# First-half normalisation scales spread by TensorE instead of through DRAM, with second-half masks, hidden casts and router low rows moved off VectorE

A Trainium2 kernel in raw Bass, reviewed for correctness before it was run.

## The reference

~~~python
import numpy as np
import jax
import jax.numpy as jnp
def _softmax(x, axis=-1):
    return jax.nn.softmax(x, axis=axis)
def _gelu(x):
    return jax.nn.gelu(x, approximate=True)
def _silu(x):
    return jax.nn.silu(x)
def _sigmoid(x):
    return jax.nn.sigmoid(x)
def _layernorm(x, axis=-1, eps=1e-05):
    m = jnp.mean(x, axis=axis, keepdims=True)
    v = jnp.var(x, axis=axis, keepdims=True)
    return (x - m) / jnp.sqrt(v + eps)
def _scatter_add(tgt, idx, src, axis=0):
    return tgt.at[idx].add(src)
def _segment_sum(src, seg, n):
    return jax.ops.segment_sum(src, seg, n)
kernel_name = 'mk_xattn_ffn_d1_seqx_r8_74f95d'
def setup_inputs(seed: int=0):
    np.random.seed(seed)
    _w = jnp.asarray
    def _rec_inputs():
        import jax
        import jax.numpy as jnp
        _rk = jax.random.key(seed)
        x = -0.000125 + 0.9999 * jax.random.normal(jax.random.fold_in(_rk, 1), (4, 256, 256), jnp.float32)
        _lenS = 256 - jax.random.randint(jax.random.fold_in(_rk, 7), (4,), 0, max(1, 256 // 4) + 1, jnp.int32)
        _lenS2 = 256 - jax.random.randint(jax.random.fold_in(_rk, 8), (4,), 0, max(1, 256 // 4) + 1, jnp.int32)
        itok_BxS_13_99985 = jax.random.randint(jax.random.fold_in(_rk, 11), (4, 256), 13, 99986, jnp.int32)
        _ctx_2048P = jax.random.normal(jax.random.fold_in(_rk, 12), (4, 16, 256), jnp.float32)
        _ctx_2048c = jax.random.dirichlet(jax.random.fold_in(_rk, 512), 0.3 * jnp.ones((16,), jnp.float32), (4, 256))
        _ctx_2048t = jnp.einsum('bsk,bkd->bsd', _ctx_2048c, _ctx_2048P)
        _ctx_2048t = _ctx_2048t * jax.lax.rsqrt(jnp.mean(jnp.square(_ctx_2048t)) + 1e-12) * 0.953939
        ctx_2048 = 6.82029e-06 + 0.0200006 * (_ctx_2048t + 0.3 * jax.random.normal(jax.random.fold_in(_rk, 612), (4, 256, 256), jnp.float32))
        return (x, itok_BxS_13_99985, ctx_2048)
    x, itok_BxS_13_99985, ctx_2048 = _rec_inputs()
    def _L0_xattn_setup():
        import jax, jax.numpy as jnp
        import numpy as np
        B, S, D = (4, 512, 256)
        E = 4
        F = 1024 // E
        VOCAB = 12500
        key = jax.random.key(seed)
        k1, k2, k3, k4, k5 = jax.random.split(key, 5)
        hidden_states = jax.random.normal(k1, (B, S, D), dtype=jnp.float32)
        token_ids = jax.random.randint(k2, (B, S), 0, VOCAB, dtype=jnp.int64)
        Wg = jax.random.normal(k3, (E, F, D), dtype=jnp.float32) * 0.02
        Wu = jax.random.normal(k4, (E, F, D), dtype=jnp.float32) * 0.02
        Wd = jax.random.normal(k5, (E, D, F), dtype=jnp.float32) * 0.02
        return {'hidden_states': hidden_states, 'token_ids': token_ids, 'Wg': Wg, 'Wu': Wu, 'Wd': Wd}
    _L0_xattn_all = _L0_xattn_setup()
    _L0_xattn_in = {k: v for k, v in _L0_xattn_all.items() if k in ()}
    del _L0_xattn_all
    def _L0_ffn_setup():
        import jax, jax.numpy as jnp
        import numpy as np
        TOP_K = 4
        ROUTED_SCALE = 1.0
        NORM_TOPK = True
        B, S, H = (1, 256, 256)
        E, I = (16, 96)
        IS = 96
        key = jax.random.key(seed)
        ks = jax.random.split(key, 8)
        s = 0.02
        return {'hidden_states': jax.random.normal(ks[0], (B, S, H), jnp.float32), 'router_w': jax.random.normal(ks[1], (E, H), jnp.float32) * s, 'e_bias': jax.random.normal(ks[2], (E,), jnp.float32) * s, 'gate_up_proj': jax.random.normal(ks[3], (E, 2 * I, H), jnp.float32) * s, 'down_proj': jax.random.normal(ks[4], (E, H, I), jnp.float32) * s, 'shared_gate_w': jax.random.normal(ks[5], (IS, H), jnp.float32) * s, 'shared_up_w': jax.random.normal(ks[6], (IS, H), jnp.float32) * s, 'shared_down_w': jax.random.normal(ks[7], (H, IS), jnp.float32) * s}
    _L0_ffn_all = _L0_ffn_setup()
    _L0_ffn_in = {k: v for k, v in _L0_ffn_all.items() if k in ('router_w', 'e_bias', 'gate_up_proj', 'down_proj', 'shared_gate_w', 'shared_up_w', 'shared_down_w')}
    del _L0_ffn_all
    return {'x': x, 'itok_BxS_13_99985': itok_BxS_13_99985, 'ctx_2048': ctx_2048, 'L0_ffn_router_w': _L0_ffn_in['router_w'], 'L0_ffn_e_bias': _L0_ffn_in['e_bias'], 'L0_ffn_gate_up_proj': _L0_ffn_in['gate_up_proj'], 'L0_ffn_down_proj': _L0_ffn_in['down_proj'], 'L0_ffn_shared_gate_w': _L0_ffn_in['shared_gate_w'], 'L0_ffn_shared_up_w': _L0_ffn_in['shared_up_w'], 'L0_ffn_shared_down_w': _L0_ffn_in['shared_down_w']}
def reference(x, itok_BxS_13_99985, ctx_2048, L0_ffn_router_w, L0_ffn_e_bias, L0_ffn_gate_up_proj, L0_ffn_down_proj, L0_ffn_shared_gate_w, L0_ffn_shared_up_w, L0_ffn_shared_down_w):
    import jax
    import jax.numpy as jnp
    def _L0_xattn_ref(hidden_states, token_ids, Wg, Wu, Wd):
        import jax, jax.numpy as jnp
        import numpy as np
        B, S, D = (4, 512, 256)
        E = 4
        F = 1024 // E
        VOCAB = 12500
        tokens_per_expert = VOCAB // E
        tid = jnp.clip(token_ids, 0, VOCAB - 1)
        expert_ids = jnp.minimum(tid // tokens_per_expert, E - 1)
        out = jnp.zeros_like(hidden_states)
        for e in range(E):
            g = jax.nn.silu(jnp.einsum('bsd,fd->bsf', hidden_states, Wg[e]))
            u = jnp.einsum('bsd,fd->bsf', hidden_states, Wu[e])
            y = jnp.einsum('bsf,df->bsd', g * u, Wd[e])
            out = jnp.where((expert_ids == e)[..., None], y, out)
        return out
    def _L0_ffn_ref(hidden_states, router_w, e_bias, gate_up_proj, down_proj, shared_gate_w, shared_up_w, shared_down_w):
        import jax, jax.numpy as jnp
        import numpy as np
        TOP_K = 4
        ROUTED_SCALE = 1.0
        NORM_TOPK = True
        B, S, H = (1, 256, 256)
        E, I = (16, 96)
        IS = 96
        orig_shape = hidden_states.shape
        x = hidden_states.reshape(-1, orig_shape[-1])
        T = x.shape[0]
        scores = jax.nn.sigmoid(x @ router_w.T)
        _, topk_idx = jax.lax.top_k(scores + e_bias[None, :], TOP_K)
        topk_w = jnp.take_along_axis(scores, topk_idx, axis=1)
        if NORM_TOPK:
            topk_w = topk_w / (topk_w.sum(axis=-1, keepdims=True) + 1e-20)
        topk_w = topk_w * ROUTED_SCALE
        combine = jnp.zeros((T, E), x.dtype).at[jnp.arange(T)[:, None], topk_idx].add(topk_w)
        def step(acc, xs):
            gu_w, d_w, c = xs
            gu = x @ gu_w.T
            g, u = jnp.split(gu, 2, axis=1)
            y = jax.nn.silu(g) * u @ d_w.T
            return (acc + c[:, None] * y, None)
        routed, _ = jax.lax.scan(step, jnp.zeros_like(x), (gate_up_proj, down_proj, combine.T))
        shared = jax.nn.silu(x @ shared_gate_w.T) * (x @ shared_up_w.T) @ shared_down_w.T
        return (routed + shared).reshape(orig_shape)
    x = x + _L0_xattn_ref(_layernorm(x, axis=-1), itok_BxS_13_99985, ctx_2048, ctx_2048, ctx_2048)
    x = x + _L0_ffn_ref(_layernorm(x, axis=-1), L0_ffn_router_w, L0_ffn_e_bias, L0_ffn_gate_up_proj, L0_ffn_down_proj, L0_ffn_shared_gate_w, L0_ffn_shared_up_w, L0_ffn_shared_down_w)
    return x
_drawn_inputs = setup_inputs
def setup_inputs(seed=0):
    import zlib
    import numpy as np
    out = dict(_drawn_inputs(seed))
    spreads = {}
    factors = {'L0_ffn_router_w': 8.0,
     'L0_ffn_e_bias': 8.0,
     'L0_ffn_gate_up_proj': 8.0,
     'L0_ffn_down_proj': 8.0,
     'L0_ffn_shared_gate_w': 5.543,
     'L0_ffn_shared_up_w': 5.477,
     'L0_ffn_shared_down_w': 5.479}
    for name, (base, spread) in spreads.items():
        noise = np.random.default_rng([zlib.crc32(name.encode()), seed]).standard_normal(out[name].shape)
        drawn = base * np.exp(spread * noise) if base else spread * noise
        out[name] = jnp.asarray(drawn.astype(out[name].dtype))
    for name, factor in factors.items():
        out[name] = (out[name] * factor).astype(out[name].dtype)
    return out
~~~

## The kernel before

This version passed the check below.

Parts that the change does not touch are left out, as marked.

~~~python
from contextlib import ExitStack
import concourse.bass as bass
from concourse import mybir
F32 = mybir.dt.float32
F32R = mybir.dt.float32r
I32 = mybir.dt.int32
U8 = mybir.dt.uint8
BF16 = mybir.dt.bfloat16
ALU = mybir.AluOpType
ACT = mybir.ActivationFunctionType
AX = mybir.AxisListType
P = 128
TOKENS = 1024
D = 256
KC = D // P
HALF = 512
HALVES = TOKENS // HALF
TT = HALF // P
E1 = 4
VOCAB = 12500
PER_EXPERT = VOCAB // E1
EPS = 1e-5
E2 = 16
TOP = 4
I = 96
CH = E2 * I // P
ITEMS = CH + 1
RW = I
SHK = P + I
SH = KC * SHK
CW = 2 * KC * P
GU = SH + CH * CW
WARM_UP = 8
LAG = 2
SENTINEL = -3.0e38
MARK = 3.0e38
STAGE = 1024
SLOTS = 4
LANES = 32
X1_AT = 2
SPREADS = 4
PAIR = TT // 2 * D
RING = HALVES * KC
NORMS = 2 * HALVES
BY_VECTOR = ((0, 2), (0, 2), (0, 1), (0, 2))
# ... lines 46 to 52 left out
def build(nc, first_d, x_d, xt_d, ids_d, ctx_d, bias_d, gu_d, wd0_d, wd_d, out_d):
# ... lines 54 to 56 left out
    with ExitStack() as ctx:
        def sb(name, shape, dt=F32):
            return ctx.enter_context(nc.sbuf_tensor(name, shape, dt))
        def sem(name):
            return ctx.enter_context(nc.semaphore(name))
        first = sb("first", [P, P + HALVES * TT * D])
        consts_sb = first[:, 0:P]
        x = first[:, P:].rearrange("p (t d) -> p t d", d=D)
        xt = sb("xt", [P, KC, TOKENS])
        stage = sb("stage", [P, SLOTS, STAGE])
        ctx_hi = sb("ctx_hi", [P, E1, KC, D], F32R)
        ctx_lo = sb("ctx_lo", [P, E1, KC, D], F32R)
        gu_hi = sb("gu_hi", [P, GU], F32R)
        gu_lo = sb("gu_lo", [P, GU], F32R)
        wd_hi = sb("wd_hi", [P, ITEMS, D], F32R)
        wd_lo = sb("wd_lo", [P, ITEMS, D], F32R)
        rstd_all = sb("rstd_all", [P, HALF])
        minus_mean = sb("minus_mean", [P, TT])
        rstd_d = nc.dram_tensor("rstd_d", (TT, P), F32, kind="Internal").ap()
        warm = sb("warm", [P, HALF], BF16)
        ids = sb("ids", [P, TOKENS], I32)
        beyond = sb("beyond", [P, E1 - 1, TOKENS], U8)
        stats = sb("stats", [P, TT, 6])
        meanvar = sb("meanvar", [P, NORMS, TT, 2])
        vareps = sb("vareps", [P, NORMS, TT])
        rstd = sb("rstd", [P, NORMS, TT])
        shift = sb("shift", [P, NORMS, TT])
        power = sb("power", [P, TT])
        xn = sb("xn", [P, TT, D])
        xn_hi = sb("xn_hi", [P, HALVES, KC, HALF], F32R)
        xn_lo = sb("xn_lo", [P, HALVES, KC, HALF], F32R)
# ... lines 88 to 106 left out
        comb_d = nc.dram_tensor("comb_d", (HALVES, LANES, HALF), F32, kind="Internal").ap()
        bank = [ctx.enter_context(nc.psum_tensor(f"bank{n}", [P, HALF], F32)) for n in range(8)]
        work = bank[0:4]
        first_ring = bank[0:2] + bank[6:8] + bank[2:4]
        acc = bank[6:8]
        x_in = [sem(f"x_in{n}") for n in range(3)]
        slot_in = [sem(f"slot_in{s}") for s in range(SLOTS)]
        ids_in, xt_in, bias_in = sem("ids_in"), sem("xt_in"), sem("bias_in")
        out_written = sem("out_written")
        w_hi, w_lo = sem("w_hi"), sem("w_lo")
        consts, warm_set = sem("consts"), sem("warm_set")
        spread_in = [sem(f"spread_in{s}") for s in range(SPREADS)]
        rows_out, rows_turned = [sem(f"rows_out{h}") for h in range(HALVES)], sem("rows_turned")
        comb_zero, x1_copied = sem("comb_zero"), sem("x1_copied")
        dstep, astep = sem("dstep"), sem("astep")
        rstd_out, rstd_in, z_scaled = sem("rstd_out"), sem("rstd_in"), sem("z_scaled")
        varied, powered, shifted = sem("varied"), sem("powered"), sem("shifted")
        normed_v, normed_a = sem("normed_v"), sem("normed_a")
        side_done = sem("side_done")
        xhi_done, xlo_done = sem("xhi_done"), sem("xlo_done")
        z_done, z_first, z_silu, h1_done = sem("z_done"), sem("z_first"), sem("z_silu"), sem("h1_done")
        h1_high = sem("h1_high")
        z_picked = sem("z_picked")
        x1_done = sem("x1_done")
        rw_done, logits_done, logit_summed, scored = sem("rw_done"), sem("logits_done"), sem("logit_summed"), sem("scored")
        gate_done, up_done, silu_done, prod_done = sem("gate_done"), sem("up_done"), sem("silu_done"), sem("prod_done")
        hid_done, hhi_done, hlo_done, down_done = sem("hid_done"), sem("hhi_done"), sem("hlo_done"), sem("down_done")
        acc_done, out_ready = sem("acc_done"), sem("out_ready")
        early = 8
        items = [(0, c) for c in range(early + 1)] + [(1, 0)]
        items += [(0, c) for c in range(early + 1, ITEMS)] + [(1, c) for c in range(1, ITEMS)]
        N = len(items)
        place = {item: g for g, item in enumerate(items)}
        side_order = [("n1", 0, 0, 4), ("n1", 0, 1, 5), ("n1", 1, 0, 4), ("n1", 1, 1, 5),
                      ("x1", 0, 0, 4), ("x1", 0, 1, 5), ("n2", 0, 0, 4), ("n2", 0, 1, 5)]
        for g in range(1, N):
            if g == X1_AT:
                side_order += [("x1", 1, 0, 5), ("x1", 1, 1, 4)]
            if g == place[1, 0] - 2:
                side_order += [("n2", 1, 0, 4), ("n2", 1, 1, 5)]
        side_at = {u[:3]: n for n, u in enumerate(side_order)}
        def wait_side_read(eng, b, n):
            before = [u for u in side_order[:n] if u[3] == b]
            if not before:
                return
            what, h, k, _ = before[-1]
            if what in ("n1", "n2"):
                count = (HALVES * KC if what == "n2" else 0) + h * KC + k + 1
                eng.wait_ge(xhi_done, max(count, KC))
                eng.wait_ge(xlo_done, count)
            elif h == 0:
                eng.wait_ge(normed_v, (HALVES + 1) * TT // 2)
                eng.wait_ge(normed_a, (HALVES + 1) * TT // 2)
            else:
                eng.wait_ge(x1_copied, k + 1)
        ring_order = [("z", n, e) for n in range(7) for e in range(E1)]
        ring_order += [("gate", 0, 0), ("up", 0, 0)] + [("z", 7, e) for e in range(E1)]
        ring_at = {u: n for n, u in enumerate(ring_order)}
        def ring_bank(what, n, e):
            return first_ring[ring_at[what, n, e] % len(first_ring)]
        def wait_ring_read(eng, what, n, e):
            at = ring_at[what, n, e] - len(first_ring)
            if at < 0:
                return
            what, n, e = ring_order[at]
            if what == "z" and e == 0:
                eng.wait_ge(z_first, n + 1)
            elif what == "z":
                eng.wait_ge(z_picked, n * (E1 - 1) + e)
        def side_bank(what, h, c):
            return bank[side_order[side_at[what, h, c]][3]]
        def widths(c):
# ... lines 179 to 242 left out
        def tile_to_norm(n, t):
# ... lines 244 to 246 left out
            return side_bank("x1", 0, t // (TT // KC))[:, at:at + D]
        def wait_normed(eng, n, t):
            mine = t in BY_VECTOR[n]
            before = sum((u in BY_VECTOR[n]) == mine for u in range(t))
            eng.wait_ge(normed_v if mine else normed_a, n * TT // 2 + before + 1)
        block = ctx.enter_context(nc.Block())
        @block.sync
        def _(sp):
            def load_piece(n):
                if n >= SLOTS:
                    sp.wait_ge(w_hi, n - SLOTS + 1)
                    sp.wait_ge(w_lo, n - SLOTS + 1)
                dram, st, _, _ = piece_aps(n)
                sp.dma_start(st, dram).then_inc(slot_in[n % SLOTS], 16)
            sp.dma_start(first[:, 0:P + PAIR], first_d).then_inc(x_in[0], 16)
            sp.dma_start(first[:, P + PAIR:P + 2 * PAIR], x_d[:, 0:PAIR]).then_inc(x_in[1], 16)
            load_piece(0)
            for n in range(1, SLOTS):
                load_piece(n)
            sp.dma_start(first[:, P + 2 * PAIR:], x_d[:, PAIR:]).then_inc(x_in[2], 16)
            sp.dma_start(ids[:], ids_d.partition_broadcast(P)).then_inc(ids_in, 16)
            sp.wait_ge(powered, 1)
            sp.dma_start(rstd_d.rearrange("t c -> c t"), rstd[:, 0], allow_slow_non_contiguous=True).then_inc(rstd_out, 16)
            sp.wait_ge(rstd_out, 16)
            sp.dma_start(rstd_all[:], rstd_d.rearrange("t c -> (t c)").partition_broadcast(P)).then_inc(rstd_in, 16)
            sp.wait_ge(rstd_in, 16)
            sp.dma_start(xt[:], xt_d).then_inc(xt_in, 16)
            sp.dma_start(bias[:], bias_d.partition_broadcast(P)).then_inc(bias_in, 16)
            for n in range(SLOTS, len(pieces) - 2):
                load_piece(n)
            def write_output(h):
                for n, (k, t) in enumerate(outs(h)):
                    sp.wait_ge(out_ready, h * KC + n + 1)
                    s = slice(h * HALF + t.start, h * HALF + t.stop)
                    sp.dma_start(out_d[:, k, s], xt[:, k, s]).then_inc(out_written, 16)
            def write_rows(h):
                sp.wait_ge(rows_turned, h + 1)
                sp.dma_start(comb_d[h].rearrange("e (q c) -> q e c", c=P), comb_row[:, h]).then_inc(rows_out[h], 16)
                sp.wait_ge(rows_out[h], 16)
            def spread_rows(g):
                h, c = items[g]
                n = by_dma(g)
                if n >= SPREADS:
                    sp.wait_ge(prod_done, n - SPREADS + 1)
                for first, last, e in parts_of_chunk(c):
                    sp.dma_start(spread(n)[first:last],
                                 comb_d[h, e].partition_broadcast(last - first)).then_inc(spread_in[n % SPREADS], 16)
            write_rows(0)
            for g in range(1, N):
# ... lines 296 to 303 left out
            write_output(1)
            sp.wait_ge(out_written, 16 * sum(len(outs(h)) for h in range(HALVES)))
        @block.gpsimd
        def _(pool):
            nc.gpsimd.memset(warm[:], 0.0).then_inc(warm_set, 1)
            nc.gpsimd.memset(power[:], -0.5).then_inc(consts, 1)
            nc.gpsimd.memset(biased[:, :, E2:], SENTINEL).then_inc(consts, 1)
            pool.wait_ge(consts, 2)
            def low_part(n):
                pool.wait_ge(w_hi, n + 1)
                pool.wait_ge(slot_in[n % SLOTS], 16 * (n // SLOTS + 1))
                _, st, hi, lo = piece_aps(n)
                if pieces[n][2] < STAGE:
                    nc.gpsimd.tensor_tensor(lo, st, hi.bitcast(F32), ALU.subtract).then_inc(w_lo, 1)
                    return
                for part in range(2):
                    s = slice(part * STAGE // 2, (part + 1) * STAGE // 2)
                    ins = nc.gpsimd.tensor_tensor(lo[:, s], st[:, s], hi[:, s].bitcast(F32), ALU.subtract)
                ins.then_inc(w_lo, 1)
            def rstd_of(n):
                pool.wait_ge(varied, n + 1)
                nc.gpsimd.tensor_tensor(rstd[:, n], vareps[:, n], power[:], ALU.pow).then_inc(powered, 1)
            nc.gpsimd.memset(comb[:], 0.0).then_inc(comb_zero, 1)
            low_part(0)
            low_part(1)
            rstd_of(0)
            low_part(2)
            low_part(3)
            rstd_of(1)
            for n in range(E1, early_pieces):
                low_part(n)
            rstd_of(2)
            low_part(early_pieces)
            low_part(early_pieces + 1)
            rstd_of(3)
            for n in range(early_pieces + 2, len(pieces)):
                low_part(n)
        @block.scalar
        def _(act):
            def high_part(n):
                act.wait_ge(slot_in[n % SLOTS], 16 * (n // SLOTS + 1))
                _, st, hi, _ = piece_aps(n)
                nc.scalar.activation(hi, st, ACT.Copy).then_inc(w_hi, 1)
            def x_high(what, h, k):
                act.wait_ge(side_done, side_at[what, h, k] + 1)
                if what == "n2":
                    act.wait_ge(z_done, (mixed[1, h, KC - 1] + 1) * E1)
                nc.scalar.activation(xn_hi[:, h, k], side_bank(what, h, k)[:], ACT.Copy).then_inc(xhi_done, 1)
            def first_z(n):
                act.wait_ge(z_done, n * E1 + 1)
                if n >= 2:
                    wait_mixed(act, n - 2)
                nc.scalar.activation(prod[:, n % 2], ring_bank("z", n, 0)[:], ACT.Copy).then_inc(z_first, 1)
            def centre(t):
                act.wait_ge(x_in[t // (TT // 2)], 16)
                nc.scalar.activation(xn[:, t], x[:, t], ACT.Copy, scale=-1.0 / D,
                                     accum_out=minus_mean[:, t:t + 1]).then_inc(astep, 1)
                act.wait_ge(astep, t // 2 + 1)
                nc.scalar.activation(xn[:, t], x[:, t], ACT.Identity, bias=minus_mean[:, t:t + 1]).then_inc(normed_a, 1)
            def apply_norm(n):
                act.wait_ge(shifted, n)
                what, hh = [("n1", 0), ("n1", 1), ("n2", 0)][n - 1]
                act.wait_ge(side_done, side_at[what, hh, 1] + 1)
                for t in range(TT):
                    if t not in BY_VECTOR[n]:
                        nc.scalar.activation(xn[:, t], tile_to_norm(n, t), ACT.Identity, bias=shift[:, n, t:t + 1],
                                             scale=rstd[:, n, t:t + 1]).then_inc(normed_a, 1)
            def silu_z(n):
                if mixes[n][1] == 0:
                    act.wait_ge(z_scaled, n + 1)
                else:
                    act.wait_ge(z_picked, (n + 1) * (E1 - 1))
                if n >= 2:
                    wait_mixed(act, n - 2)
                nc.scalar.activation(act_sb[:, n % 2], prod[:, n % 2], ACT.Silu).then_inc(z_silu, 1)
            def score(h):
                nc.scalar.preload_act_table(ACT.Sigmoid)
                act.wait_ge(logit_summed, h + 1)
                nc.scalar.activation(scores[:], logit[:], ACT.Sigmoid).then_inc(scored, 1)
                nc.scalar.preload_act_table(ACT.Silu)
            def copy_x1(h):
                act.wait_ge(normed_v, HALVES * TT // 2)
                for pair in range(KC):
                    act.wait_ge(side_done, side_at["x1", h, pair] + 1)
                    at = h * TT + pair * (TT // KC)
                    nc.scalar.activation(x[:, at:at + TT // KC].rearrange("p t d -> p (t d)"),
                                         side_bank("x1", h, pair)[:], ACT.Copy).then_inc(x1_copied, 1)
            def router_logits(h):
                act.wait_ge(gate_done, place[h, 0] + 1)
                if h:
                    act.wait_ge(logit_summed, h)
                for q in range(TT):
                    ins = nc.scalar.activation(logits[q * LANES:(q + 1) * LANES, :],
                                               gate_bank(place[h, 0])[RW:, q * P:(q + 1) * P], ACT.Copy)
                ins.then_inc(logits_done, 1)
            def silu_gate(g):
                w = widths(items[g][1])
                act.wait_ge(gate_done, g + 1)
                if g >= 2:
                    act.wait_ge(hid_done, g - 1)
                else:
                    act.wait_ge(h1_done, HALVES * KC)
                nc.scalar.activation(act_sb[0:w, g % 2], gate_bank(g)[0:w, :], ACT.Silu).then_inc(silu_done, 1)
            def hid_high(g):
                w = widths(items[g][1])
                act.wait_ge(hid_done, g + 1)
                if g in former:
                    wait_down(act, former[g])
                elif g < RING:
                    act.wait_ge(z_done, (mixed[2, g // KC, KC - 1] + 1) * E1)
                nc.scalar.activation(h_hi[0:w, slot[g]], hid[0:w, g % 2], ACT.Copy).then_inc(hhi_done, 1)
            nc.scalar.preload_act_table(ACT.Silu)
            centre(1)
            centre(3)
            high_part(0)
            x_high("n1", 0, 0)
            high_part(1)
            high_part(2)
            high_part(3)
            first_z(0)
            apply_norm(1)
            first_z(1)
            x_high("n1", 1, 0)
            x_high("n1", 1, 1)
            silu_z(0)
            silu_z(1)
            first_z(2)
            silu_z(2)
            first_z(3)
            high_part(4)
            high_part(5)
            high_part(6)
            first_z(4)
            high_part(7)
            high_part(8)
            first_z(5)
            silu_z(5)
            apply_norm(2)
            x_high("n2", 0, 0)
            x_high("n2", 0, 1)
            first_z(6)
            router_logits(0)
            score(0)
            silu_gate(0)
            first_z(7)
            hid_high(0)
            late_pieces = {1: 9, 2: 10, 3: 11, 5: 12, 6: 13, 7: 14}
            for g in range(1, N):
# ... lines 452 to 467 left out
        def _(dve):
            steps = [0]
            def step(ins):
                steps[0] += 1
                ins.then_inc(dstep, 1)
                return steps[0]
            def tile_stats(n, t):
# ... lines 475 to 485 left out
            def centre(t):
                dve.wait_ge(x_in[t // (TT // 2)], 16)
                tile_stats(0, t)
                dve.wait_ge(dstep, steps[0])
                step(nc.vector.bn_aggr(meanvar[:, 0, t], stats[:, t]))
                dve.wait_ge(dstep, steps[0])
                nc.vector.tensor_scalar(xn[:, t], x[:, t], meanvar[:, 0, t, 0:1], None, ALU.subtract).then_inc(normed_v, 1)
            def scale(n):
                dve.wait_ge(rstd_in, 16)
                dve.wait_ge(z_picked, (n + 1) * (E1 - 1))
                nc.vector.tensor_tensor(prod[:, n % 2], prod[:, n % 2], rstd_all[:], ALU.mult).then_inc(z_scaled, 1)
            def layer_norm_apply(n):
                dve.wait_ge(powered, n + 1)
                nc.vector.scalar_tensor_tensor(out=shift[:, n], in0=meanvar[:, n, :, 0], scalar=-1.0, in1=rstd[:, n],
                                               op0=ALU.mult, op1=ALU.mult).then_inc(shifted, 1)
                what, hh = [("n1", 0), ("n1", 1), ("n2", 0)][n - 1]
                dve.wait_ge(side_done, side_at[what, hh, 1] + 1)
                for t in range(TT):
                    if t in BY_VECTOR[n]:
                        nc.vector.tensor_scalar(xn[:, t], tile_to_norm(n, t), meanvar[:, n, t, 0:1], rstd[:, n, t:t + 1],
                                                ALU.subtract, ALU.mult).then_inc(normed_v, 1)
            def x_low(what, h, k):
                n = (HALVES * KC if what == "n2" else 0) + h * KC + k
                dve.wait_ge(xhi_done, max(n + 1, KC))
                dve.wait_ge(side_done, side_at[what, h, k] + 1)
                nc.vector.tensor_tensor(xn_lo[:, h, k], side_bank(what, h, k)[:], xn_hi[:, h, k].bitcast(F32),
                                        ALU.subtract).then_inc(xlo_done, 1)
            def thresholds(h, experts=range(1, E1)):
                dve.wait_ge(ids_in, 16)
                for e in experts:
                    last = step(nc.vector.tensor_scalar(beyond[:, e - 1, h * HALF:(h + 1) * HALF],
                                                        ids[:, h * HALF:(h + 1) * HALF],
                                                        float(e * PER_EXPERT), None, ALU.is_ge))
                return last
            def pick(n, masked, experts=range(1, E1)):
                h = mixes[n][1]
                dve.wait_ge(z_first, n + 1)
                dve.wait_ge(dstep, masked)
                for e in experts:
                    dve.wait_ge(z_done, n * E1 + e + 1)
                    if e > 1:
                        dve.wait_ge(z_picked, n * (E1 - 1) + e - 1)
                    nc.vector.copy_predicated(prod[:, n % 2], beyond[:, e - 1, h * HALF:(h + 1) * HALF],
                                              ring_bank("z", n, e)[:]).then_inc(z_picked, 1)
            def hidden_1(n):
                _, h, m = mixes[n]
                b = h * KC + m
                dve.wait_ge(z_silu, b + 1)
                last = step(nc.vector.tensor_tensor(hid[:, b % 2], act_sb[:, n % 2], prod[:, n % 2], ALU.mult))
                dve.wait_ge(dstep, last)
                nc.vector.tensor_scalar(h_hi[:, b], hid[:, b % 2], 1.0, None, ALU.mult).then_inc(h1_high, 1)
                dve.wait_ge(h1_high, b + 1)
                nc.vector.tensor_tensor(h_lo[:, b], hid[:, b % 2], h_hi[:, b].bitcast(F32),
                                        ALU.subtract).then_inc(h1_done, 1)
            def add_block_1(n):
                _, h, m = mixes[n]
                dve.wait_ge(xt_in, 16)
                dve.wait_ge(z_picked, (n + 1) * (E1 - 1))
                o = xt[:, m, h * HALF:(h + 1) * HALF]
                nc.vector.tensor_tensor(o, prod[:, n % 2], o, ALU.add).then_inc(x1_done, 1)
            def router_low_rows():
                n = gu_piece(0)
                dve.wait_ge(w_hi, n + 1)
                dve.wait_ge(w_lo, n + 1)
                hi, lo = (w[:, 0:SH].rearrange("p (k c) -> p k c", k=KC) for w in (gu_hi, gu_lo))
                nc.vector.tensor_copy(hi[:, :, RW + E2:RW + 2 * E2], lo[:, :, RW:RW + E2].bitcast(F32)).then_inc(rw_done, 1)
            def turn_logits(h):
                dve.wait_ge(logits_done, h + 1)
                step(nc.vector.transpose(turned[:].rearrange("p t r -> p (t r)"), logits[:]))
                dve.wait_ge(dstep, steps[0])
                if h:
                    dve.wait_ge(scored, h)
                nc.vector.tensor_tensor(logit[:], turned[:, :, 0:E2], turned[:, :, E2:], ALU.add).then_inc(logit_summed, 1)
            def mark_best(h):
                dve.wait_ge(scored, h + 1)
                dve.wait_ge(consts, 2)
                dve.wait_ge(bias_in, 16)
                last = step(nc.vector.tensor_tensor(
                    biased[:, :, 0:E2], scores[:], bias[:].unsqueeze(1).to_broadcast([P, TT, E2]), ALU.add))
                dve.wait_ge(dstep, last)
                for t in range(TT):
                    last = step(nc.vector.max(best[:, t], biased[:, t, 0:E2]))
                dve.wait_ge(dstep, last)
                last = step(nc.vector.memset(best[:, :, TOP:], SENTINEL))
                dve.wait_ge(dstep, last)
                for t in range(TT):
                    last = step(nc.vector.match_replace(marked[:, t], best[:, t], biased[:, t], MARK))
                return last
            def normalise_scores(h, marks):
                dve.wait_ge(dstep, marks)
                last = step(nc.vector.scalar_tensor_tensor(out=weight[:], in0=marked[:, :, 0:E2], scalar=MARK, in1=scores[:],
                                                           op0=ALU.is_equal, op1=ALU.mult))
                dve.wait_ge(dstep, last)
                last = step(nc.vector.tensor_reduce(wsum[:], weight[:], AX.X, ALU.add))
                dve.wait_ge(dstep, last)
                last = step(nc.vector.tensor_scalar(wsume[:], wsum[:], 1e-20, None, ALU.add))
                dve.wait_ge(dstep, last)
                last = step(nc.vector.reciprocal(winv[:], wsume[:]))
                dve.wait_ge(dstep, last)
                dve.wait_ge(comb_zero, 1)
                last = step(nc.vector.tensor_tensor(comb[:, :, 0:E2], weight[:], winv[:].unsqueeze(2).to_broadcast([P, TT, E2]), ALU.mult))
                dve.wait_ge(dstep, last)
                nc.vector.transpose(comb_row[:, h], comb[:].rearrange("p t r -> p (t r)")).then_inc(rows_turned, 1)
            def product(g):
# ... lines 590 to 597 left out
                if g < 2:
                    dve.wait_ge(x1_done, HALVES * KC)
                nc.vector.tensor_tensor(prod[:, g % 2], act_sb[:, g % 2], rows, ALU.mult).then_inc(prod_done, 1)
            def hidden_2(g):
                w = widths(items[g][1])
# ... lines 603 to 609 left out
                src = (act_sb if items[g][1] == 0 else prod)[0:w, g % 2]
                nc.vector.tensor_tensor(hid[0:w, g % 2], src, up_bank(g)[0:w, :], ALU.mult).then_inc(hid_done, 1)
            def hid_low(g):
                w = widths(items[g][1])
# ... lines 614 to 622 left out
            centre(2)
            tile_stats(0, 1)
            dve.wait_ge(side_done, side_at["n1", 0, 1] + 1)
            nc.vector.tensor_scalar(xn_hi[:, 0, 1], side_bank("n1", 0, 1)[:], 1.0, None, ALU.mult).then_inc(xhi_done, 1)
            x_low("n1", 0, 0)
            x_low("n1", 0, 1)
            tile_stats(0, 3)
            layer_norm_vars(0, (1, 3))
            dve.wait_ge(x_in[2], 16)
            for t in range(TT):
                tile_stats(1, t)
            layer_norm_vars(1)
            masked = [thresholds(0)]
            pick(0, masked[0], [1])
            layer_norm_apply(1)
            pick(0, masked[0], [2, 3])
            scale(0)
            x_low("n1", 1, 0)
            x_low("n1", 1, 1)
            hidden_1(0)
            pick(1, masked[0])
            scale(1)
            hidden_1(1)
            masked.append(thresholds(1))
            pick(2, masked[1])
            hidden_1(2)
            pick(3, masked[0])
            add_block_1(3)
            pick(4, masked[0])
            add_block_1(4)
            router_low_rows()
            pick(5, masked[1], [1])
            for t in range(TT):
                tile_stats(2, t)
            layer_norm_vars(2)
            pick(5, masked[1], [2, 3])
            layer_norm_apply(2)
            hidden_1(5)
            x_low("n2", 0, 0)
            x_low("n2", 0, 1)
            pick(6, masked[1], [1])
            turn_logits(0)
            pick(6, masked[1], [2])
            normalise_scores(0, mark_best(0))
            pick(6, masked[1], [3])
            add_block_1(6)
            pick(7, masked[1], [1])
            hidden_2(0)
            pick(7, masked[1], [2, 3])
            add_block_1(7)
# ... lines 673 to 694 left out
        def _(pe):
            def side_wait(what, h, c):
                u = side_at[what, h, c]
                b = side_order[u][3]
# ... lines 699 to 714 left out
            def x1_transposes(h, pair):
                pe.wait_ge(x1_done, (h + 1) * KC)
                b = side_wait("x1", h, pair)
                for t in range(TT // KC):
                    at = h * HALF + (pair * (TT // KC) + t) * P
                    for k in range(KC):
                        ins = nc.tensor.transpose(b[:, t * D + k * P:t * D + (k + 1) * P], xt[:, k, at:at + P],
                                                  consts_sb[:, 0:P])
                ins.then_inc(side_done, 1)
            def mix(n, between={}, experts=range(E1), features=range(KC)):
                layer, h, m = mixes[n]
                f = slice(m * P, (m + 1) * P)
# ... lines 727 to 730 left out
                def operands(k, low):
                    if layer == 1:
                        pe.wait_ge(xlo_done if low else xhi_done, h * KC + (k + 1 if h or low else KC))
                    else:
                        pe.wait_ge(h1_done if low else h1_high, h * KC + k + 1)
                def term(e, k, a, b, start=False, stop=False):
                    return nc.tensor.matmul(ring_bank("z", n, e)[:], (ctx_hi, ctx_lo)[a][:, e, k, f], parts[k][b],
                                            start=start, stop=stop)
                for e in experts:
                    if 0 in features:
                        wait_ring_read(pe, "z", n, e)
                    for k in features:
                        if e == 0:
                            operands(k, False)
                        term(e, k, 0, 0, start=(k == 0))
                        term(e, k, 1, 0)
                        if e == 0:
                            operands(k, True)
                        ins = term(e, k, 0, 1, stop=(k == KC - 1))
                    if KC - 1 in features:
                        ins.then_inc(z_done, 1)
                    if e in between:
                        between[e]()
            def first_mix():
                z = [ring_bank("z", 0, e)[:] for e in range(E1)]
                f = slice(0, P)
                def high(e):
                    pe.wait_ge(w_hi, e + 1)
                    for k in range(KC):
                        nc.tensor.matmul(z[e], ctx_hi[:, e, k, f], xn_hi[:, 0, k], start=(k == 0), stop=False)
                def weights_low(e, last=True):
                    pe.wait_ge(w_lo, e + 1)
                    for k in range(KC):
                        ins = nc.tensor.matmul(z[e], ctx_lo[:, e, k, f], xn_hi[:, 0, k], start=False, stop=last and k == KC - 1)
                    if last:
                        ins.then_inc(z_done, 1)
                def x_low(e, last=False):
                    for k in range(KC):
                        pe.wait_ge(xlo_done, k + 1)
                        ins = nc.tensor.matmul(z[e], ctx_hi[:, e, k, f], xn_lo[:, 0, k], start=False, stop=last and k == KC - 1)
                    if last:
                        ins.then_inc(z_done, 1)
                pe.wait_ge(xhi_done, KC)
                high(0)
                weights_low(0, last=False)
                high(1)
                x_low(0, last=True)
                x_low(1)
                weights_low(1)
                high(2)
                x_low(2)
                high(3)
                x_low(3)
                weights_low(2)
                weights_low(3)
            def gate_or_up(g, up):
                h, c = items[g]
                w = widths(c)
                if h == 0:
                    n = gu_piece(c)
                    pe.wait_ge(w_hi, n + 1)
                    pe.wait_ge(w_lo, n + 1)
                if c == 0:
                    pe.wait_ge(rw_done, 1)
                if g == 0:
                    wait_ring_read(pe, "up" if up else "gate", 0, 0)
                elif g == 1 and not up:
                    pe.wait_ge(z_first, len(mixes))
                elif g == 1:
                    pe.wait_ge(z_picked, (len(mixes) - 1) * (E1 - 1) + 1)
                elif up:
                    pe.wait_ge(hid_done, g - 1)
                else:
                    pe.wait_ge(silu_done, g - 1)
                    if items[g - 2][1] == 0:
                        pe.wait_ge(logits_done, items[g - 2][0] + 1)
                out = (up_bank if up else gate_bank)(g)
                for k in range(KC):
# ... lines 809 to 811 left out
                    if c == 0:
                        pe.wait_ge(xhi_done, (HALVES + h) * KC + k + 1)
                        nc.tensor.matmul(out[0:rows, :], gu_hi[:, wide], xn_hi[:, h, k], start=(k == 0), stop=False)
                        nc.tensor.matmul(out[0:w, :], gu_lo[:, cols], xn_hi[:, h, k], start=False, stop=False)
                        pe.wait_ge(xlo_done, (HALVES + h) * KC + k + 1)
                    else:
                        nc.tensor.matmul(out[:], gu_lo[:, cols], xn_hi[:, h, k], start=(k == 0), stop=False)
# ... lines 819 to 875 left out
def kernel(**inputs):
# ... lines 877 to 903 left out
    aps = [nc.dram_tensor(k, v.shape, mybir.dt.from_np(v.dtype), kind="ExternalInput").ap() for k, v in arrays.items()]
    out = nc.dram_tensor("out_d", (P, KC, TOKENS), F32, kind="ExternalOutput").ap()
# ... lines 906 to 910 left out
~~~

## The change

The change removes the DRAM round trip that turned the first half's reciprocal standard deviations into a row on every partition. TensorE now transposes a broadcast column of `rstd` into side bank 4, and ScalarE copies the bank to `rstd_all`. To relieve VectorE, the second-half expert masks go to GpSimd, and ScalarE takes two of the four hidden casts and the router's low rows. VectorE's picks and hidden products are reordered so that they fill the time spent waiting for the other engines.

~~~diff
--- before.py
+++ after.py
@@ -71,9 +71,8 @@
         wd_hi = sb("wd_hi", [P, ITEMS, D], F32R)
         wd_lo = sb("wd_lo", [P, ITEMS, D], F32R)
         rstd_all = sb("rstd_all", [P, HALF])
         minus_mean = sb("minus_mean", [P, TT])
-        rstd_d = nc.dram_tensor("rstd_d", (TT, P), F32, kind="Internal").ap()
         warm = sb("warm", [P, HALF], BF16)
         ids = sb("ids", [P, TOKENS], I32)
         beyond = sb("beyond", [P, E1 - 1, TOKENS], U8)
         stats = sb("stats", [P, TT, 6])
@@ -118,9 +117,10 @@
         spread_in = [sem(f"spread_in{s}") for s in range(SPREADS)]
         rows_out, rows_turned = [sem(f"rows_out{h}") for h in range(HALVES)], sem("rows_turned")
         comb_zero, x1_copied = sem("comb_zero"), sem("x1_copied")
         dstep, astep = sem("dstep"), sem("astep")
-        rstd_out, rstd_in, z_scaled = sem("rstd_out"), sem("rstd_in"), sem("z_scaled")
+        rstd_in, z_scaled = sem("rstd_in"), sem("z_scaled")
+        h1_product, later_masks = sem("h1_product"), sem("later_masks")
         varied, powered, shifted = sem("varied"), sem("powered"), sem("shifted")
         normed_v, normed_a = sem("normed_v"), sem("normed_a")
         side_done = sem("side_done")
         xhi_done, xlo_done = sem("xhi_done"), sem("xlo_done")
@@ -136,9 +136,9 @@
         items = [(0, c) for c in range(early + 1)] + [(1, 0)]
         items += [(0, c) for c in range(early + 1, ITEMS)] + [(1, c) for c in range(1, ITEMS)]
         N = len(items)
         place = {item: g for g, item in enumerate(items)}
-        side_order = [("n1", 0, 0, 4), ("n1", 0, 1, 5), ("n1", 1, 0, 4), ("n1", 1, 1, 5),
+        side_order = [("n1", 0, 0, 4), ("n1", 0, 1, 5), ("rstd", 0, 0, 4), ("n1", 1, 0, 4), ("n1", 1, 1, 5),
                       ("x1", 0, 0, 4), ("x1", 0, 1, 5), ("n2", 0, 0, 4), ("n2", 0, 1, 5)]
         for g in range(1, N):
             if g == X1_AT:
                 side_order += [("x1", 1, 0, 5), ("x1", 1, 1, 4)]
@@ -153,8 +153,10 @@
             if what in ("n1", "n2"):
                 count = (HALVES * KC if what == "n2" else 0) + h * KC + k + 1
                 eng.wait_ge(xhi_done, max(count, KC))
                 eng.wait_ge(xlo_done, count)
+            elif what == "rstd":
+                eng.wait_ge(rstd_in, 1)
             elif h == 0:
                 eng.wait_ge(normed_v, (HALVES + 1) * TT // 2)
                 eng.wait_ge(normed_a, (HALVES + 1) * TT // 2)
             else:
@@ -264,13 +266,8 @@
             for n in range(1, SLOTS):
                 load_piece(n)
             sp.dma_start(first[:, P + 2 * PAIR:], x_d[:, PAIR:]).then_inc(x_in[2], 16)
             sp.dma_start(ids[:], ids_d.partition_broadcast(P)).then_inc(ids_in, 16)
-            sp.wait_ge(powered, 1)
-            sp.dma_start(rstd_d.rearrange("t c -> c t"), rstd[:, 0], allow_slow_non_contiguous=True).then_inc(rstd_out, 16)
-            sp.wait_ge(rstd_out, 16)
-            sp.dma_start(rstd_all[:], rstd_d.rearrange("t c -> (t c)").partition_broadcast(P)).then_inc(rstd_in, 16)
-            sp.wait_ge(rstd_in, 16)
             sp.dma_start(xt[:], xt_d).then_inc(xt_in, 16)
             sp.dma_start(bias[:], bias_d.partition_broadcast(P)).then_inc(bias_in, 16)
             for n in range(SLOTS, len(pieces) - 2):
                 load_piece(n)
@@ -329,8 +326,12 @@
             rstd_of(0)
             low_part(2)
             low_part(3)
             rstd_of(1)
+            pool.wait_ge(ids_in, 16)
+            for e in range(1, E1):
+                nc.gpsimd.tensor_scalar(beyond[:, e - 1, HALF:], ids[:, HALF:], float(e * PER_EXPERT), None,
+                                        ALU.is_ge).then_inc(later_masks, 1)
             for n in range(E1, early_pieces):
                 low_part(n)
             rstd_of(2)
             low_part(early_pieces)
@@ -367,8 +368,20 @@
                 for t in range(TT):
                     if t not in BY_VECTOR[n]:
                         nc.scalar.activation(xn[:, t], tile_to_norm(n, t), ACT.Identity, bias=shift[:, n, t:t + 1],
                                              scale=rstd[:, n, t:t + 1]).then_inc(normed_a, 1)
+            def spread_rstd():
+                act.wait_ge(side_done, side_at["rstd", 0, 0] + 1)
+                nc.scalar.activation(rstd_all[:], side_bank("rstd", 0, 0)[:], ACT.Copy).then_inc(rstd_in, 1)
+            def hidden_high(b):
+                act.wait_ge(h1_product, b + 1)
+                nc.scalar.activation(h_hi[:, b], hid[:, b % 2], ACT.Copy).then_inc(h1_high, 1)
+            def router_low_rows():
+                n = gu_piece(0)
+                act.wait_ge(w_hi, n + 1)
+                act.wait_ge(w_lo, n + 1)
+                hi, lo = (w[:, 0:SH].rearrange("p (k c) -> p k c", k=KC) for w in (gu_hi, gu_lo))
+                nc.scalar.activation(hi[:, :, RW + E2:RW + 2 * E2], lo[:, :, RW:RW + E2].bitcast(F32), ACT.Copy).then_inc(rw_done, 1)
             def silu_z(n):
                 if mixes[n][1] == 0:
                     act.wait_ge(z_scaled, n + 1)
                 else:
@@ -420,23 +433,27 @@
             high_part(1)
             high_part(2)
             high_part(3)
             first_z(0)
+            spread_rstd()
             apply_norm(1)
             first_z(1)
             x_high("n1", 1, 0)
             x_high("n1", 1, 1)
             silu_z(0)
+            hidden_high(0)
             silu_z(1)
             first_z(2)
+            first_z(3)
             silu_z(2)
-            first_z(3)
+            hidden_high(2)
             high_part(4)
             high_part(5)
             high_part(6)
             first_z(4)
             high_part(7)
             high_part(8)
+            router_low_rows()
             first_z(5)
             silu_z(5)
             apply_norm(2)
             x_high("n2", 0, 0)
@@ -519,22 +536,31 @@
                 return last
             def pick(n, masked, experts=range(1, E1)):
                 h = mixes[n][1]
                 dve.wait_ge(z_first, n + 1)
-                dve.wait_ge(dstep, masked)
+                if h == 0:
+                    dve.wait_ge(dstep, masked)
+                else:
+                    dve.wait_ge(later_masks, E1 - 1)
                 for e in experts:
                     dve.wait_ge(z_done, n * E1 + e + 1)
                     if e > 1:
                         dve.wait_ge(z_picked, n * (E1 - 1) + e - 1)
                     nc.vector.copy_predicated(prod[:, n % 2], beyond[:, e - 1, h * HALF:(h + 1) * HALF],
                                               ring_bank("z", n, e)[:]).then_inc(z_picked, 1)
-            def hidden_1(n):
+            def hidden_product(n):
                 _, h, m = mixes[n]
                 b = h * KC + m
                 dve.wait_ge(z_silu, b + 1)
-                last = step(nc.vector.tensor_tensor(hid[:, b % 2], act_sb[:, n % 2], prod[:, n % 2], ALU.mult))
-                dve.wait_ge(dstep, last)
+                nc.vector.tensor_tensor(hid[:, b % 2], act_sb[:, n % 2], prod[:, n % 2], ALU.mult).then_inc(h1_product, 1)
+            def hidden_cast(n):
+                _, h, m = mixes[n]
+                b = h * KC + m
+                dve.wait_ge(h1_product, b + 1)
                 nc.vector.tensor_scalar(h_hi[:, b], hid[:, b % 2], 1.0, None, ALU.mult).then_inc(h1_high, 1)
+            def hidden_low(n):
+                _, h, m = mixes[n]
+                b = h * KC + m
                 dve.wait_ge(h1_high, b + 1)
                 nc.vector.tensor_tensor(h_lo[:, b], hid[:, b % 2], h_hi[:, b].bitcast(F32),
                                         ALU.subtract).then_inc(h1_done, 1)
             def add_block_1(n):
@@ -542,14 +568,8 @@
                 dve.wait_ge(xt_in, 16)
                 dve.wait_ge(z_picked, (n + 1) * (E1 - 1))
                 o = xt[:, m, h * HALF:(h + 1) * HALF]
                 nc.vector.tensor_tensor(o, prod[:, n % 2], o, ALU.add).then_inc(x1_done, 1)
-            def router_low_rows():
-                n = gu_piece(0)
-                dve.wait_ge(w_hi, n + 1)
-                dve.wait_ge(w_lo, n + 1)
-                hi, lo = (w[:, 0:SH].rearrange("p (k c) -> p k c", k=KC) for w in (gu_hi, gu_lo))
-                nc.vector.tensor_copy(hi[:, :, RW + E2:RW + 2 * E2], lo[:, :, RW:RW + E2].bitcast(F32)).then_inc(rw_done, 1)
             def turn_logits(h):
                 dve.wait_ge(logits_done, h + 1)
                 step(nc.vector.transpose(turned[:].rearrange("p t r -> p (t r)"), logits[:]))
                 dve.wait_ge(dstep, steps[0])
@@ -631,34 +651,41 @@
             dve.wait_ge(x_in[2], 16)
             for t in range(TT):
                 tile_stats(1, t)
             layer_norm_vars(1)
-            masked = [thresholds(0)]
+            masked = [thresholds(0), None]
             pick(0, masked[0], [1])
             layer_norm_apply(1)
             pick(0, masked[0], [2, 3])
             scale(0)
+            pick(1, masked[0], [1, 2])
             x_low("n1", 1, 0)
             x_low("n1", 1, 1)
-            hidden_1(0)
-            pick(1, masked[0])
+            hidden_product(0)
+            pick(1, masked[0], [3])
             scale(1)
-            hidden_1(1)
-            masked.append(thresholds(1))
+            hidden_low(0)
+            hidden_product(1)
+            hidden_cast(1)
+            hidden_low(1)
             pick(2, masked[1])
-            hidden_1(2)
-            pick(3, masked[0])
+            pick(3, masked[0], [1])
+            hidden_product(2)
+            pick(3, masked[0], [2])
+            hidden_low(2)
+            pick(3, masked[0], [3])
             add_block_1(3)
             pick(4, masked[0])
             add_block_1(4)
-            router_low_rows()
             pick(5, masked[1], [1])
             for t in range(TT):
                 tile_stats(2, t)
             layer_norm_vars(2)
             pick(5, masked[1], [2, 3])
             layer_norm_apply(2)
-            hidden_1(5)
+            hidden_product(5)
+            hidden_cast(5)
+            hidden_low(5)
             x_low("n2", 0, 0)
             x_low("n2", 0, 1)
             pick(6, masked[1], [1])
             turn_logits(0)
@@ -750,8 +777,14 @@
                     if KC - 1 in features:
                         ins.then_inc(z_done, 1)
                     if e in between:
                         between[e]()
+            def rstd_rows():
+                pe.wait_ge(powered, 1)
+                b = side_wait("rstd", 0, 0)
+                for t in range(TT):
+                    ins = nc.tensor.transpose(b[:, t * P:(t + 1) * P], rstd[:, 0, t:t + 1].to_broadcast([P, P]), consts_sb[:, 0:P])
+                ins.then_inc(side_done, 1)
             def first_mix():
                 z = [ring_bank("z", 0, e)[:] for e in range(E1)]
                 f = slice(0, P)
                 def high(e):
@@ -780,8 +813,9 @@
                 high(2)
                 x_low(2)
                 high(3)
                 x_low(3)
+                rstd_rows()
                 weights_low(2)
                 weights_low(3)
             def gate_or_up(g, up):
                 h, c = items[g]
~~~

## The check

The check is the build for the chip, then a run in the instruction-level simulator with its race detector on. The run must end, and the outputs must be finite and agree with the reference within bounds. The ways it can end:

A. it passes
B. a data race: two accesses to the same memory (SBUF, PSUM or DRAM) that nothing orders, a PSUM bank conflict among them
C. a semaphore race: a wait that different increments can meet, or an increment or clear that is not ordered with a wait and can change what the wait sees
D. deadlock or hang: instructions wait on each other for ever, whether the build finds the cycle, the simulator stops, or the run times out
E. NaN or inf turns up in an output or on the way
F. wrong values: finite, but they differ from the reference by more than the check allows
G. a read of memory that was never written or still holds another tile's data, or an access out of bounds
H. the build refuses the kernel: no space, an operand or instruction that the hardware rules do not allow, or a check of the builder such as low-precision accumulation
I. the chip stops the program with an error

## The review, before the run

**`rstd_all` and `rstd_in` (least trusted).**
- Before, a DMA wrote `rstd_all` with `.then_inc(rstd_in, 16)`. Now the only writer is ScalarE: `nc.scalar.activation(rstd_all[:], ...).then_inc(rstd_in, 1)`, called once from `spread_rstd()`. The semaphore can never pass 1.
- It has two consumers. `wait_side_read` has the new branch `eng.wait_ge(rstd_in, 1)`, which matches.
- The other is VectorE's `scale(n)`, which lies between `centre` and `layer_norm_apply`. No hunk touches it, so it still begins `dve.wait_ge(rstd_in, 16)`. No other increment of `rstd_in` exists, because the hunk in the sync block deletes both the DMA and its own wait for 16.

VectorE's order is `pick(0, ..., [1])`, `layer_norm_apply(1)`, `pick(0, ..., [2, 3])`, `scale(0)`. At `scale(0)` it needs 16 and sees 1.
- `z_scaled` therefore stays 0, and ScalarE stops at or before `silu_z(0)`, which needs 1.
- `x_low("n1", 1, 0)` never runs, so PE cannot get its second-half low operands.
- `h1_product` stays 0 and no output is ever written, so SP waits too.

**Whether anything fails earlier.**
- Side bank 4: the PE write in `rstd_rows` calls `side_wait("rstd", 0, 0)`. The previous user is `("n1", 0, 0, 4)`, giving `xhi_done >= 2` and `xlo_done >= 1`. ScalarE then reads after `side_done >= 3`, which is `side_at` 2 plus 1. The next writer, `("n1", 1, 0, 4)`, waits for `rstd_in >= 1`. Safe.
- The order of `side_done`: `rstd_rows` runs inside `first_mix`, after the two first-half transposes, and matches its place in `side_order`. All visible waits use `side_at`, so the shift by one carries through.
- Reaching `rstd_rows`: `powered >= 1` needs `varied >= 1`. VectorE gives that after its first-half `x_low` calls, without needing anything later from PE. GpSimd runs `rstd_of(0)` after two low parts whose high parts ScalarE has already issued. No cycle here.
- Layout: `rstd[:, 0, t:t + 1].to_broadcast([P, P])` transposed gives `out[j, c] = rstd[c, t]` at columns `t * P + c`, the order `rstd_all` needs. Four outputs of 128 columns fill 512 fp32, one bank.
- Masks: GpSimd writes `beyond[..., HALF:]` after `ids_in >= 16`, while `thresholds(0)` on VectorE writes only the first half. Second-half picks wait for `later_masks >= 3`, and exactly three increments exist. `masked[1]` being `None` is harmless, since that branch never uses it.

**Code behind the stuck wait.**
- `h1_high` is raised by ScalarE, VectorE, ScalarE, VectorE for b = 0 to 3. `hidden_low(0)` precedes `hidden_cast(1)`, and `hidden_low(1)` precedes `hidden_product(2)`, so the counts are ordered. `hid[:, 0]` is not rewritten before `hidden_high(0)` has read it.
- `first_z(3)` ahead of `silu_z(2)` writes `prod[:, 1]` behind `wait_mixed(act, 1)`, and VectorE finishes mix 1 before `pick(2)`.
- `router_low_rows` on ScalarE waits for both weight parts and still raises `rw_done` once. The old VectorE version needed the same low part before `layer_norm_vars(2)`, so GpSimd reaches it.

**Build rules.** GpSimd touches no PSUM here. It takes an int32 to uint8 compare in SBUF, and PE reads a zero-step column. Neither is forbidden by any rule seen, though a small doubt remains. No use of the removed `rstd_d`, `rstd_out` or `hidden_1` is visible.

Numerics are not reached. The wait for 16 against a maximum of 1 is decisive, and it comes before any other doubtful place.

Chances: A 1%, B 1%, C 1%, D 94%, E 0%, F 1%, G 0%, H 2%, I 0%.

Forecast: D

## The result

The version deadlocked.

~~~text
DeadlockException: Deadlock detected!
simulate(): machine quiescent with 43 timeline(s) still parked — deadlock:
  core 0 I-1220: parked on DeviceAcquire { device: Engine { engine: PE, component: WAIT_STAGE }, role: OTHER, parts: DeviceParts { mask: 65535, mode: 0 } }
  core 0 I-1220: parked on SemWait { wait: SyncWait { sync_type: semaphore, id: 137, ant_name: Some("xlo_done"), wait_mode: sem_ge_imm, wait_value: Some(3), wait_reg: None }, receive_overhead_ns: 29 }
  core 0 I-1222: parked on DeviceAcquire { device: Engine { engine: PE, component: WAIT_STAGE }, role: OTHER, parts: DeviceParts { mask: 65535, mode: 0 } }
  core 0 I-1223: parked on DeviceAcquire { device: Engine { engine: PE, component: WAIT_STAGE }, role: OTHER, parts: DeviceParts { mask: 65535, mode: 0 } }
  core 0 I-1225: parked on DeviceAcquire { device: Engine { engine: PE, component: WAIT_STAGE }, role: OTHER, parts: DeviceParts { mask: 65535, mode: 0 } }
  core 0 I-1227: parked on DeviceAcquire { device: Engine { engine: PE, component: WAIT_STAGE }, role: OTHER, parts: DeviceParts { mask: 65535, mode: 0 } }
  core 0 I-1228: parked on DeviceAcquire { device: Engine { engine: PE, component: WAIT_STAGE }, role: OTHER, parts: DeviceParts { mask: 65535, mode: 0 } }
  core 0 I-1229: parked on DeviceAcquire { device: Engine { engine: PE, component: WAIT_STAGE }, role: OTHER, parts: DeviceParts { mask: 65535, mode: 0 } }
  core 0 I-1230: parked on DeviceAcquire { device: Engine { engine: PE, component: WAIT_STAGE }, role: OTHER, parts: DeviceParts { mask: 65535, mode: 0 } }
  core 0 I-1242: parked on DeviceA
~~~

## The repair

A later version passed the same check. Against the failing version:

~~~diff
--- before.py
+++ after.py
@@ -502,19 +502,19 @@
                 nc.vector.tensor_scalar(vareps[:, n], meanvar[:, n, :, 1], EPS, None, ALU.add).then_inc(varied, 1)
             def centre(t):
                 dve.wait_ge(x_in[t // (TT // 2)], 16)
                 tile_stats(0, t)
                 dve.wait_ge(dstep, steps[0])
                 step(nc.vector.bn_aggr(meanvar[:, 0, t], stats[:, t]))
                 dve.wait_ge(dstep, steps[0])
                 nc.vector.tensor_scalar(xn[:, t], x[:, t], meanvar[:, 0, t, 0:1], None, ALU.subtract).then_inc(normed_v, 1)
             def scale(n):
-                dve.wait_ge(rstd_in, 16)
+                dve.wait_ge(rstd_in, 1)
                 dve.wait_ge(z_picked, (n + 1) * (E1 - 1))
                 nc.vector.tensor_tensor(prod[:, n % 2], prod[:, n % 2], rstd_all[:], ALU.mult).then_inc(z_scaled, 1)
             def layer_norm_apply(n):
                 dve.wait_ge(powered, n + 1)
                 nc.vector.scalar_tensor_tensor(out=shift[:, n], in0=meanvar[:, n, :, 0], scalar=-1.0, in1=rstd[:, n],
                                                op0=ALU.mult, op1=ALU.mult).then_inc(shifted, 1)
                 what, hh = [("n1", 0), ("n1", 1), ("n2", 0)][n - 1]
                 dve.wait_ge(side_done, side_at[what, hh, 1] + 1)
                 for t in range(TT):
~~~

## Why

**The fault.** The change gave `rstd_in` a new producer and left one of its consumers with the old count.

Before the change, `rstd_all` was filled by a DMA ending in `.then_inc(rstd_in, 16)`. The Trainium skill's page "DMA: Bandwidth & Descriptors" explains the 16: up to sixteen DMA engines count into the semaphore, and only the full 16 means all the data has landed.

Now ScalarE writes the buffer in `spread_rstd()` and ends with `.then_inc(rstd_in, 1)`. That function is called once, so the semaphore stops at 1. The new branch in `wait_side_read` asks for 1. VectorE's `scale(n)` lies outside every hunk and still begins with `dve.wait_ge(rstd_in, 16)`.

**Places in code order.**
- VectorE runs `pick(0, masked[0], [2, 3])`, then `scale(0)`, then `pick(1, masked[0], [1, 2])`, then `x_low("n1", 1, 0)`.
- ScalarE runs `first_z(0)`, `spread_rstd()`, `apply_norm(1)`, `first_z(1)`, the two second-half `x_high` calls, then `silu_z(0)`.
- PE calls `rstd_rows()` inside `first_mix` and comes to the second-half mixes later.

**How the message comes about.** VectorE reaches `scale(0)`, needs 16 and can only ever see 1. No other increment of `rstd_in` remains, so this is a wait on a count that nobody posts, not a ring of engines that each hold something.

The two first-half calls, `x_low("n1", 0, 0)` and `x_low("n1", 0, 1)`, come before that point, so `xlo_done` stands at 2. In `mix`, the low operand of layer 1 waits for `h * KC + (k + 1 if h or low else KC)`. For `h = 1`, `k = 0` that is 2 + 1 = 3.

The tool prints a PE instruction parked on `xlo_done` with `wait_value: Some(3)`. The third increment belongs to `x_low("n1", 1, 0)`, which VectorE has queued behind `scale(0)`. PE therefore waits for VectorE, and VectorE waits for an increment that does not exist. That instruction, I-1220, is also listed on `WAIT_STAGE`, as are the later PE instructions whose lines are printed in full, which fits instructions queued behind its wait.

By the code, ScalarE can get no further than `silu_z(0)`, which needs `z_scaled` at 1, and `scale(0)` never posts it. The printed part of the message does not show ScalarE.

In the code shown, the only other wait for `xlo_done` at 3 is in `wait_side_read`, for `("x1", 0, 0)`. `x1_transposes` waits for `x1_done` first, and that is still 0, so the parked instruction is the mix's.

**The repair.** One line differs: `dve.wait_ge(rstd_in, 16)` becomes `dve.wait_ge(rstd_in, 1)`. Everything else in the hunk is context.

It is a cure. The single increment sits on the one ScalarE instruction that writes all of `rstd_all[:]`, so waiting for 1 still orders VectorE's read after the write. The repaired version passed the same check, race detector included.

That run also clears the rest of the change from blame: the transposes into side bank 4, the GpSimd masks, the split hidden functions, the reordered picks and `router_low_rows` on ScalarE all stayed as they were.

**Not settled.** The message is cut off, so VectorE's own park on `rstd_in` is not seen. It is inferred from the code, and the one-line repair confirms it.

## On a chip

It would hang on a chip too: by the code no instruction can bring `rstd_in` above 1, so `scale(0)` would never start, VectorE would stop there and no output would be written. The Trainium skill's page "Debugging Trainium Hangs" names unsatisfiable semaphore waits as a usual cause of hangs, which end in an execution timeout. The faulty version was not run on a chip.

## The review in hindsight

The review named the fault and chose the right letter. The deciding step was listing every consumer of `rstd_in` once its producer had changed, including code that no hunk shows: "No hunk touches it, so it still begins `dve.wait_ge(rstd_in, 16)`." It then checked that no other increment could make up the difference.

It also foresaw the symptom. "`x_low("n1", 1, 0)` never runs, so PE cannot get its second-half low operands" is the `xlo_done` wait for 3 that the tool printed.

It asked as well whether anything could fail before `scale(0)`, going through the side bank order and the path to `rstd_rows`. That is what allowed a firm forecast. The passing repair, which left all of that code alone, bears those closures out.

## What to carry to other kernels

When a buffer's producer moves from a DMA to a compute engine, the semaphore's step changes, here from 16 to 1. Search the whole kernel for every wait on that semaphore, because a consumer outside the diff keeps the old number. For each wait, compare its value with the largest total the remaining increments can reach. In the deadlock message, the parked instruction may be a downstream victim: find who posts the missing count and see what that engine is queued behind.
